# A change to a kernel

A Trainium2 kernel in Tile for eight cores. Each change is traced through the code before it is run; then its result is given, and at the end why.

## The inputs

From the reference program:

~~~python
kernel_name = 'mk_seq_preln_d1_jaxref_r4_95ad8f'
~~~

The reference program's inputs, by name, type and shape, before any split over the cores:

~~~text
L0_attn_hidden_states: bfloat16 [1, 2048, 512]
L0_attn_Wq: bfloat16 [512, 512]
L0_attn_Wk: bfloat16 [512, 512]
L0_attn_Wv: bfloat16 [512, 512]
L0_attn_Wb: bfloat16 [512, 8]
L0_attn_conv_q: bfloat16 [512, 4]
L0_attn_conv_k: bfloat16 [512, 4]
L0_attn_conv_v: bfloat16 [512, 4]
L0_attn_norm_w: bfloat16 [64]
L0_attn_Wo: bfloat16 [512, 512]
L0_ffn_gate_w: bfloat16 [16, 512]
L0_ffn_expert_up_w: bfloat16 [16, 704, 512]
L0_ffn_expert_down_w: bfloat16 [16, 512, 352]
L0_ffn_shared_up_w: bfloat16 [1408, 512]
L0_ffn_shared_down_w: bfloat16 [512, 704]
~~~

## The kernel

This version passes the check below.

~~~python
from concourse import mybir
import concourse.bass as bass
AF = mybir.ActivationFunctionType
OP = mybir.AluOpType
AX = mybir.AxisListType
BF = mybir.dt.bfloat16
F32 = mybir.dt.float32
I32 = mybir.dt.int32
G8 = [list(range(8))]
ALL = ("core_a", "core_b", "hbm")
CAP = 96
ROUNDS = (256 + CAP - 1) // CAP
def input_shard_spec():
    return {
        "L0_attn_hidden_states": (None, ALL, None),
        "L0_attn_conv_q": (ALL, None),
        "L0_attn_conv_k": (ALL, None),
        "L0_attn_conv_v": (ALL, None),
        "L0_ffn_expert_up_w": (ALL, None, None),
        "L0_ffn_expert_down_w": (ALL, None, None),
        "L0_ffn_shared_down_w": (None, ALL),
    }
def kernel(tc, ins, outs):
    nc = tc.nc
    x_d = ins["L0_attn_hidden_states"]
    out_d = outs[0]
    pid = nc.sync.partition_id()
    nosync = mybir.DependencyInfo(mybir.DependencyClass.NoSync, mybir.DependencyReason.DATA)
    cp = tc.sbuf_pool(name="const", bufs=1)
    with cp as cp, tc.sbuf_pool(name="keep", bufs=1) as kp, tc.psum_pool(name="psum", bufs=8) as pp:
        def ps(shape, dt=F32):
            return pp.tile(shape, dt, name="ps", tag="ps")
        flip = [0]
        def evac(out, in_):
            flip[0] ^= 1
            if flip[0]:
                return nc.scalar.copy(out, in_)
            return nc.vector.tensor_copy(out, in_)
        def after(inst, *earlier):
            for e in earlier:
                tc.add_manual_dep(inst.ins, e.ins.name, nosync, reason="issue order")
            return inst
        def warm(n, rhs):
            pd = ps([128, 512])
            for _ in range(n):
                nc.tensor.matmul(pd[:], onesb[:], rhs, start=True, stop=True)
        def exchange(pairs, stream, **kw):
            outs_ = [o for o, _, _ in pairs]
            with tc.collective(replica_groups=G8, shared_outs=outs_, sems=len(pairs), stream=stream) as cc:
                for sem, (o, i, pat) in zip(cc.sems, pairs):
                    kind = "rearrange" if "S" in pat.split("->")[0] else "repeat"
                    n = cc.remote_dma_broadcast_einops(o, i, remote_sem=sem, **{kind: pat})
                    cc.wait_inc(sem, n, acquire=[o])
        onesb = cp.tile([128, 128], BF, name="onesb")
        nc.gpsimd.memset(onesb[:], 1.0)
        ident = cp.tile([128, 128], BF, name="ident")
        nc.gpsimd.affine_select(
            out=ident[:], in_=onesb[:], compare_op=OP.is_equal, fill=0.0, base=0, pattern=[[-1, 128]], channel_multiplier=1
        )
        zer = cp.tile([128, 512], BF, name="zer")
        nc.vector.memset(zer[:], 0.0)
        nc.scalar.preload_act_table_set("natural_log_exp_and_others")
        eps5 = cp.tile([128, 1], F32, name="eps5")
        nc.gpsimd.memset(eps5[:], 1e-5)
        epso = cp.tile([128, 1], F32, name="epso")
        nc.gpsimd.memset(epso[:], 0.04096e-6)
        mlow = cp.tile([128, 128], BF, name="mlow")
        nc.gpsimd.memset(mlow[:], -1.0)
        nc.gpsimd.affine_select(
            out=mlow[:], in_=mlow[:], compare_op=OP.is_gt, fill=0.0, base=0, pattern=[[-1, 128]], channel_multiplier=1
        )
        mup = cp.tile([128, 128], BF, name="mup")
        nc.gpsimd.affine_select(
            out=mup[:], in_=onesb[:], compare_op=OP.is_ge, fill=0.0, base=0, pattern=[[1, 128]], channel_multiplier=-1
        )
        mupx = cp.tile([128, 128], BF, name="mupx")
        nc.gpsimd.affine_select(
            out=mupx[:], in_=onesb[:], compare_op=OP.is_gt, fill=0.0, base=0, pattern=[[1, 128]], channel_multiplier=-1
        )
        mlow64 = cp.tile([128, 64], BF, name="mlow64")
        id64 = cp.tile([128, 64], BF, name="id64")
        for lo in (0, 64):
            sl = slice(lo, lo + 64)
            nc.gpsimd.tensor_copy(mlow64[sl, :], mlow[sl, sl])
            nc.gpsimd.tensor_copy(id64[sl, :], ident[sl, sl])
        bones = cp.tile([128, 128], BF, name="bones")
        nc.gpsimd.memset(bones[:], 0.0)
        nc.gpsimd.memset(bones[0:64, 0:64], 1.0)
        nc.gpsimd.memset(bones[64:128, 64:128], 1.0)
        iota = cp.tile([128, CAP], F32, name="iota")
        nc.gpsimd.iota(iota[:], pattern=[[1, CAP]], base=1, channel_multiplier=0, allow_small_or_imprecise_dtypes=True)
        iotab = cp.tile([128, CAP], BF, name="iotab")
        nc.gpsimd.tensor_copy(iotab[:], iota[:])
        def newton_rsqrt(pool, y, v, shape):
            ti = pool.tile(shape, I32, name="nwt_i")
            t = pool.tile(shape, F32, name="nwt_t")
            nc.vector.tensor_scalar(ti[:], v.bitcast(I32), 1, None, OP.arith_shift_right)
            nc.vector.tensor_scalar(y.bitcast(I32), ti[:], -1, 0x5F3759DF, OP.mult, OP.add)
            for _ in range(3):
                nc.vector.scalar_tensor_tensor(t[:], y, -0.5, y, OP.mult, OP.mult)
                nc.vector.tensor_tensor(t[:], t[:], v, OP.mult)
                nc.vector.scalar_tensor_tensor(y, t[:], 1.5, y, OP.add, OP.mult)
        def exp_rsqrt(pool, y, v, shape, add, nm):
            t = pool.tile(shape, F32, name="lnt" + nm)
            nc.scalar.activation(t[:], v, AF.Ln, bias=add)
            return nc.scalar.activation(y, t[:], AF.Exp, scale=-0.5)
        def layernorm(pool, dst, src, nm):
            st = pool.tile([128, 2, 6], F32, name="st" + nm)
            mv = pool.tile([128, 2, 2], F32, name="mv" + nm)
            rs = pool.tile([128, 2, 2], F32, name="rs" + nm)
            for t in range(2):
                nc.vector.bn_stats(st[:, t, :], src[:, t, :])
                nc.vector.bn_aggr(mv[:, t, :], st[:, t, :])
            exp_rsqrt(pool, rs[:, :, 0], mv[:, :, 1], [128, 2], eps5[:], nm)
            nc.vector.scalar_tensor_tensor(rs[:, :, 1], mv[:, :, 0], -1.0, rs[:, :, 0], OP.mult, OP.mult)
            for t in range(2):
                nc.vector.tensor_scalar(dst[:, t, :], src[:, t, :], rs[:, t, 0:1], rs[:, t, 1:2], OP.mult, OP.add)
        def transpose_x(dst, src):
            for k2 in range(2):
                pt = ps([128, 2, 256], BF)
                for k in range(2):
                    for t in range(2):
                        kc = k2 * 2 + k
                        nc.tensor.transpose(
                            pt[:, k, t * 128 : t * 128 + 128], src[:, t, kc * 128 : kc * 128 + 128], ident[:]
                        )
                evac(dst[:, k2 * 2 : k2 * 2 + 2, :], pt[:])
        x_s = kp.tile([128, 2, 512], BF, name="x_s")
        wo = kp.tile([128, 8, 512], BF, name="wo")
        upT = kp.tile([128, 4, 2, 704], BF, name="upT")
        dnT = kp.tile([128, 2, 3, 512], BF, name="dnT")
        suT = kp.tile([128, 4, 2, 88], BF, name="suT")
        sdT = kp.tile([88, 512], BF, name="sdT")
        gT = kp.tile([128, 4, 16], BF, name="gT")
        suA = kp.tile([128, 8, 4, 2, 88], BF, name="suA")
        sdA = kp.tile([88, 8, 512], BF, name="sdA")
        kv = kp.tile([128, 8, 256], BF, name="kv")
        q = kp.tile([64, 8, 256], BF, name="q")
        beta = kp.tile([128, 8, 2], F32, name="beta")
        nwf = kp.tile([128, 1], F32, name="nwf")
        dkv = kp.tile([128, 4, 128], BF, name="dkv")
        dq = kp.tile([64, 4, 64], BF, name="dq")
        o_s = kp.tile([128, 8, 128], BF, name="o_s")
        o_r = kp.tile([128, 8, 128], BF, name="o_r")
        rows = [(0, 128), (128, 128), (256, 96), (352, 128), (480, 128), (608, 96)]
        with tc.sbuf_pool(name="raw", bufs=1) as rp:
            nc.sync.dma_start(out=x_s[:], in_=x_d[0].rearrange("(t p) d -> p t d", p=128))
            wk = rp.tile([128, 4, 512], BF, name="wk")
            wv = rp.tile([128, 4, 512], BF, name="wv")
            wq = rp.tile([128, 4, 512], BF, name="wq")
            wb = rp.tile([128, 4, 8], BF, name="wb")
            nc.scalar.dma_start(out=wk[:], in_=ins["L0_attn_Wk"][:, :].rearrange("(k p) c -> p k c", p=128))
            nc.sync.dma_start(out=wv[:], in_=ins["L0_attn_Wv"][:, :].rearrange("(k p) c -> p k c", p=128))
            nc.scalar.dma_start(out=wq[:], in_=ins["L0_attn_Wq"][:, :].rearrange("(k p) c -> p k c", p=128))
            nc.sync.dma_start(out=wb[:], in_=ins["L0_attn_Wb"][:, :].rearrange("(k p) c -> p k c", p=128))
            cvb = rp.tile([128, 2, 4], BF, name="cvb")
            nc.sync.dma_start(out=cvb[0:64, 0, :], in_=ins["L0_attn_conv_k"][:, :])
            nc.sync.dma_start(out=cvb[64:128, 0, :], in_=ins["L0_attn_conv_v"][:, :])
            nc.sync.dma_start(out=cvb[0:64, 1, :], in_=ins["L0_attn_conv_q"][:, :])
            gw = rp.tile([16, 512], BF, name="gw")
            nc.sync.dma_start(out=gw[:], in_=ins["L0_ffn_gate_w"][:, :])
            su_r = rp.tile([88, 2, 512], BF, name="su_r")
            sd_r = rp.tile([128, 4, 88], BF, name="sd_r")
            for i in range(2):
                nc.sync.dma_start(out=su_r[:, i, :], in_=ins["L0_ffn_shared_up_w"][bass.ds(pid * 88 + i * 704, 88), :])
            nc.sync.dma_start(out=sd_r[:], in_=ins["L0_ffn_shared_down_w"][:, :].rearrange("(c p) i -> p c i", p=128))
            up_r = rp.tile([128, 2, 6, 512], BF, name="up_r")
            dn_r = rp.tile([128, 2, 4, 352], BF, name="dn_r")
            for e in range(2):
                upw = ins["L0_ffn_expert_up_w"][e]
                for i, gu in ((0, 0), (3, 352)):
                    nc.sync.dma_start(
                        out=up_r[:, e, i : i + 2, :], in_=upw[gu : gu + 256, :].rearrange("(c p) d -> p c d", p=128)
                    )
                    nc.sync.dma_start(out=up_r[0:96, e, i + 2, :], in_=upw[gu + 256 : gu + 352, :])
                nc.sync.dma_start(
                    out=dn_r[:, e, :, :], in_=ins["L0_ffn_expert_down_w"][e].rearrange("(c p) i -> p c i", p=128)
                )
            nwb = rp.tile([128, 1], BF, name="nwb")
            for b in range(2):
                nc.sync.dma_start(
                    out=nwb[b * 64 : b * 64 + 64, :], in_=ins["L0_attn_norm_w"][:].rearrange("(p o) -> p o", o=1)
                )
            warm(16, zer[:])
            xn = rp.tile([128, 2, 512], BF, name="xn")
            layernorm(rp, xn, x_s, "a")
            xnT = rp.tile([128, 4, 256], BF, name="xnT")
            transpose_x(xnT, xn)
            wkv = rp.tile([128, 4, 8, 2, 64], BF, name="wkv")
            nc.vector.tensor_copy(wkv[:, :, :, 0, :], wk[:].rearrange("p k (h d) -> p k h d", d=64))
            nc.vector.tensor_copy(wkv[:, :, :, 1, :], wv[:].rearrange("p k (h d) -> p k h d", d=64))
            kv_s = rp.tile([128, 8, 256], BF, name="kv_s")
            q_s = rp.tile([64, 8, 256], BF, name="q_s")
            b_s = rp.tile([128, 8, 2], F32, name="b_s")
            pb = ps([128, 2, 8])
            for t in range(2):
                for kc in range(4):
                    nc.tensor.matmul(
                        pb[:, t, :], xnT[:, kc, t * 128 : t * 128 + 128], wb[:, kc, :], start=kc == 0, stop=kc == 3
                    )
            bt = rp.tile([128, 8, 2], F32, name="bt")
            i_bt = nc.scalar.activation(bt[:], pb[:].rearrange("p t h -> p h t"), AF.Exp, scale=-1.0)
            after(nc.scalar.preload_act_table_set("silu_and_others"), i_bt)
            nc.vector.tensor_scalar(bt[:], bt[:], 1.0, None, OP.add)
            nc.vector.reciprocal(b_s[:], bt[:])
            for h2 in range(4):
                p1 = ps([128, 2, 256])
                for i in range(2):
                    h = h2 * 2 + i
                    for kc in range(4):
                        nc.tensor.matmul(
                            p1[:, i, :],
                            wkv[:, kc, h, :, :].rearrange("p i d -> p (i d)"),
                            xnT[:, kc, :],
                            start=kc == 0,
                            stop=kc == 3,
                        )
                evac(kv_s[:, h2 * 2 : h2 * 2 + 2, :], p1[:])
            for h2 in range(4):
                p1 = ps([64, 2, 256])
                for i in range(2):
                    h = h2 * 2 + i
                    for kc in range(4):
                        i_pq = nc.tensor.matmul(
                            p1[:, i, :], wq[:, kc, h * 64 : h * 64 + 64], xnT[:, kc, :], start=kc == 0, stop=kc == 3
                        )
                evac(q_s[:, h2 * 2 : h2 * 2 + 2, :], p1[:])
            pat = "R p S f -> S p R f"
            exchange([(kv[:], kv_s[:], pat), (q[:], q_s[:], pat), (beta[:], b_s[:], pat)], "attn")
            cvf = rp.tile([128, 2, 4], F32, name="cvf")
            nc.vector.tensor_copy(cvf[:, 0, :], cvb[:, 0, :])
            nc.vector.tensor_copy(cvf[0:64, 1, :], cvb[0:64, 1, :])
            for i in range(4):
                nc.vector.tensor_scalar(dkv[:, i, :], ident[:], cvf[:, 0, i : i + 1], None, OP.mult)
                nc.vector.tensor_scalar(dq[:, i, :], ident[0:64, 0:64], cvf[0:64, 1, i : i + 1], None, OP.mult)
            for i in range(2):
                pt = ps([128, 4, 88], BF)
                for kc in range(4):
                    after(nc.tensor.transpose(pt[:, kc, :], su_r[:, i, kc * 128 : kc * 128 + 128], ident[0:88, 0:88]), i_pq)
                evac(suT[:, :, i, :], pt[:])
            pt = ps([88, 512], BF)
            for j in range(4):
                after(nc.tensor.transpose(pt[:, j * 128 : j * 128 + 128], sd_r[:, j, :], ident[:]), i_pq)
            evac(sdT[:], pt[:])
            exchange(
                [
                    (
                        suA[:].rearrange("p r k g i -> p r (k g i)"),
                        suT[:].rearrange("p k g i -> p (k g i)"),
                        "R p f -> S p R f",
                    ),
                    (sdA[:], sdT[:], "R p f -> S p R f"),
                ],
                "shared",
            )
            pt = ps([128, 4, 16], BF)
            for kc in range(4):
                after(nc.tensor.transpose(pt[:, kc, :], gw[:, kc * 128 : kc * 128 + 128], ident[0:16, 0:16]), i_pq)
            evac(gT[:], pt[:])
            for e in range(2):
                for i, (r0, rn) in enumerate(rows):
                    pt = ps([128, 4, 128], BF)
                    for kc in range(4):
                        after(nc.tensor.transpose(
                            pt[:, kc, 0:rn], up_r[0:rn, e, i, kc * 128 : kc * 128 + 128], ident[0:rn, 0:rn]
                        ), i_pq)
                    evac(upT[:, :, e, r0 : r0 + rn], pt[:, :, 0:rn])
                for c in range(3):
                    rn = rows[c][1]
                    pt = ps([128, 512], BF)
                    for j in range(4):
                        after(nc.tensor.transpose(
                            pt[0:rn, j * 128 : j * 128 + 128], dn_r[:, e, j, c * 128 : c * 128 + rn], ident[:]
                        ), i_pq)
                    evac(dnT[0:rn, e, c, :], pt[0:rn, :])
            nc.vector.tensor_scalar(nwf[:], nwb[:], 8.0, None, OP.mult)
        kvf = kv[:].rearrange("p r f -> p (r f)")
        qf = q[:].rearrange("p r f -> p (r f)")
        bet = beta[:].rearrange("p r t -> p (r t)")
        with tc.sbuf_pool(name="delta", bufs=1, reuse_waits="tile") as dp:
            for b in range(2):
                nc.sync.dma_start(
                    out=wo[b * 64 : b * 64 + 64, :, :], in_=ins["L0_attn_Wo"][:, :].rearrange("(h v) c -> v h c", v=64)
                )
            Sall = dp.tile([64, 17, 64], BF, name="Sall")
            T = [dict() for _ in range(4)]
            def tl(g, nm, shape, dt=BF, bufs=1):
                T[g][nm] = t = dp.tile(shape, dt, name=f"{nm}{g}", bufs=bufs)
                return t
            def st_conv(g):
                t0 = g * 512
                kvc = tl(g, "kvc", [128, 512])
                qc = tl(g, "qc", [64, 512])
                for src, dg, dst, M in ((kvf, dkv, kvc, 128), (qf, dq, qc, 64)):
                    pc = ps([M, 512])
                    for i in (3, 2, 1, 0):
                        s = 3 - i
                        lo = s if g == 0 else 0
                        nc.tensor.matmul(
                            pc[:, lo:512], dg[:, i, :], src[:, t0 + lo - s : t0 + 512 - s], start=i == 3, stop=i == 0
                        )
                    T[g]["silu"] = nc.scalar.activation(dst[:], pc[:], AF.Silu)
            shr = {}
            def st_ksq(g):
                kvc = T[g]["kvc"]
                ksq = tl(g, "ksq", [64, 512])
                nc.vector.tensor_tensor(ksq[:], kvc[0:64, :], kvc[0:64, :], OP.mult)
                if g == 0:
                    shr["pss"] = ps([128, 16])
                for j in range(4):
                    n = g * 4 + j
                    nc.tensor.matmul(
                        shr["pss"][:, n : n + 1], ksq[:, j * 128 : j * 128 + 128], onesb[0:64, 0:1], start=True, stop=True
                    )
            sc = dp.tile([128, 4, 16], F32, name="sc")
            def st_scal(g):
                if g:
                    return
                nc.vector.tensor_scalar(sc[:, 0, :], shr["pss"][:], 1e-6, None, OP.add)
                newton_rsqrt(dp, sc[:, 1, :], sc[:, 0, :], [128, 16])
                nc.vector.tensor_tensor(sc[:, 2, :], sc[:, 1, :], bet, OP.mult)
                nc.vector.tensor_tensor(sc[:, 3, :], sc[:, 2, :], sc[:, 1, :], OP.mult)
            def dg(g, lo=0, hi=128):
                return sc[lo:hi, 3, g * 4 : g * 4 + 4].unsqueeze(2).broadcast_to([hi - lo, 4, 64])
            def st_g(g):
                kvc = T[g]["kvc"]
                pg = T[g]["pg"] = ps([128, 2, 4, 64])
                for j in range(4):
                    h0, h1 = (slice(j * 128 + h * 64, j * 128 + h * 64 + 64) for h in range(2))
                    nc.tensor.matmul(pg[0:64, 0, j, :], kvc[0:64, h0], kvc[0:64, h0], start=True, stop=True)
                    nc.tensor.matmul(pg[64:128, 0, j, :], kvc[0:64, h1], kvc[0:64, h1], start=True, stop=True)
                    nc.tensor.matmul(pg[64:128, 1, j, :], kvc[0:64, h1], kvc[0:64, h0], start=True, stop=True)
            def st_mt(g):
                kvc, qc = T[g]["kvc"], T[g]["qc"]
                pm = ps([128, 4, 128])
                for j in range(4):
                    sl = slice(j * 128, j * 128 + 128)
                    nc.tensor.matmul(pm[:, j, :], kvc[0:64, sl], qc[:, sl], start=True, stop=True)
                MT = tl(g, "MT", [128, 4, 128])
                nc.vector.tensor_tensor(MT[:], pm[:], mup[:].unsqueeze(1).broadcast_to([128, 4, 128]), OP.mult)
            def st_n(g):
                nmask = tl(g, "nmask", [128, 4, 64])
                eng = nc.gpsimd if g > 1 else nc.vector
                eng.tensor_tensor(nmask[:], mlow64[:].unsqueeze(1).broadcast_to([128, 4, 64]), dg(g), OP.mult)
                P = tl(g, "P", [128, 4, 64], bufs=2)
                N21 = tl(g, "N21", [128, 4, 64])
                pg = T[g]["pg"]
                nc.vector.tensor_tensor(P[:], pg[:, 0], nmask[:], OP.mult)
                nc.vector.scalar_tensor_tensor(N21[64:128], pg[64:128, 1], -1.0, dg(g, 64, 128), OP.mult, OP.mult)
            TTf = dp.tile([128, 16, 128], BF, name="TTf")
            nc.gpsimd.memset(TTf[64:128, :, 0:64], 0.0)
            H = (slice(0, 64), slice(64, 128))
            def st_tr(g):
                kvc = T[g]["kvc"]
                pk = ps([128, 4, 128], BF)
                for j in range(4):
                    nc.tensor.transpose(pk[:, j, :], kvc[:, j * 128 : j * 128 + 128], ident[:])
                kvt = tl(g, "kvt", [128, 4, 128])
                nc.scalar.copy(kvt[:], pk[:])
            def st_rv(g):
                kvt = T[g]["kvt"]
                RV = tl(g, "RV", [128, 4, 128])
                eb = sc[:, 2, g * 4 : g * 4 + 4].unsqueeze(2).broadcast_to([128, 4, 64])
                nc.gpsimd.tensor_tensor(RV[:, :, 0:64], kvt[:, :, 64:128], eb, OP.mult)
                nc.gpsimd.tensor_tensor(RV[:, :, 64:128], kvt[:, :, 0:64], dg(g), OP.mult)
            def st_qse(g):
                qse = tl(g, "qse", [128, 2, 128])
                qc4 = T[g]["qc"][:].rearrange("p (r b t) -> p r b t", r=2, b=2)
                for b in range(2):
                    nc.scalar.activation(
                        qse[b * 64 : b * 64 + 64, :, :], qc4[:, :, b, :], AF.Square, scale=float(0.04096**0.5)
                    )
            def st_nt(g):
                P = T[g]["P"]
                PT = tl(g, "PT", [128, 4, 64], bufs=2)
                TT = tl(g, "TT", [128, 4, 64], bufs=2)
                pn = ps([128, 4, 64], BF)
                for j in range(4):
                    for h in H:
                        nc.tensor.transpose(pn[h, j, :], P[h, j, :], ident[h, h])
                nc.scalar.copy(PT[:], pn[:])
                nc.vector.tensor_tensor(TT[:], pn[:], id64[:].unsqueeze(1).broadcast_to([128, 4, 64]), OP.add)
            def st_sq(lv):
                def f(g):
                    P, PT = T[g]["P"], T[g]["PT"]
                    P2 = tl(g, "P", [128, 4, 64], bufs=2)
                    pa = ps([128, 4, 64])
                    for j in range(4):
                        for h in H:
                            nc.tensor.matmul(pa[h, j, :], PT[h, j, :], P[h, j, :], start=True, stop=True)
                    nc.scalar.copy(P2[:], pa[:])
                    if lv < 5:
                        PT2 = tl(g, "PT", [128, 4, 64], bufs=2)
                        pa = ps([128, 4, 64])
                        for j in range(4):
                            for h in H:
                                nc.tensor.matmul(pa[h, j, :], P[h, j, :], PT[h, j, :], start=True, stop=True)
                        if g < 3:
                            nc.scalar.copy(PT2[:], pa[:])
                        else:
                            nc.vector.tensor_copy(PT2[:], pa[:])
                return f
            def st_tt(lv):
                def f(g):
                    P, TT = T[g]["P"], T[g]["TT"]
                    if lv < 5:
                        TT2 = tl(g, "TT", [128, 4, 64], bufs=2)
                    pa = ps([128, 4, 64])
                    for j in range(4):
                        for h in H:
                            nc.tensor.matmul(pa[h, j, :], P[h, j, :], TT[h, j, :], start=True, stop=True)
                    if lv < 5:
                        nc.vector.tensor_tensor(TT2[:], pa[:], TT[:], OP.add)
                    else:
                        for h in H:
                            nc.vector.tensor_tensor(TTf[h, g * 4 : g * 4 + 4, h], pa[h], TT[h], OP.add)
                return f
            def st_x(g):
                TT, N21 = TTf[:, g * 4 : g * 4 + 4, :], T[g]["N21"]
                T11 = tl(g, "T11", [64, 4, 64])
                X = tl(g, "X", [64, 4, 64])
                pt = ps([64, 4, 64], BF)
                for j in range(4):
                    nc.tensor.transpose(pt[:, j, :], TT[0:64, j, 0:64], ident[0:64, 0:64])
                px = ps([64, 4, 64])
                for j in range(4):
                    nc.tensor.matmul(px[:, j, :], N21[64:128, j, :], TT[64:128, j, 64:128], start=True, stop=True)
                nc.scalar.copy(T11[:], pt[:])
                nc.vector.tensor_copy(X[:], px[:])
            def st_t21(g):
                T11, X = T[g]["T11"], T[g]["X"]
                px = ps([64, 4, 64])
                for j in range(4):
                    nc.tensor.matmul(px[:, j, :], T11[:, j, :], X[:, j, :], start=True, stop=True)
                nc.scalar.copy(TTf[0:64, g * 4 : g * 4 + 4, 64:128], px[:])
            def st_u(g):
                RV = T[g]["RV"]
                UW = tl(g, "UW", [128, 4, 128])
                pu = ps([128, 4, 128])
                for j in range(4):
                    nc.tensor.matmul(pu[:, j, :], TTf[:, g * 4 + j, :], RV[:, j, :], start=True, stop=True)
                nc.scalar.copy(UW[:], pu[:])
            def st_ab(g):
                UW, kvt, MT, qc = T[g]["UW"], T[g]["kvt"], T[g]["MT"], T[g]["qc"]
                pab = ps([64, 4, 2, 64])
                for j in range(4):
                    nc.tensor.matmul(pab[:, j, 0, :], UW[:, j, 64:128], kvt[:, j, 0:64], start=True, stop=True)
                    nc.tensor.matmul(pab[:, j, 1, :], kvt[:, j, 0:64], UW[:, j, 0:64], start=True, stop=True)
                AT = tl(g, "AT", [64, 4, 64])
                Bn = tl(g, "Bn", [64, 4, 64], F32)
                nc.vector.tensor_tensor(
                    AT[:], ident[0:64, 0:64].unsqueeze(1).broadcast_to([64, 4, 64]), pab[:, :, 0, :], OP.subtract
                )
                nc.scalar.copy(Bn[:], pab[:, :, 1, :])
                pqt = ps([64, 4, 128])
                for j in range(4):
                    nc.tensor.matmul(pqt[:, j, :], UW[:, j, 64:128], MT[:, j, :], start=True, stop=True)
                Qt = tl(g, "Qt", [64, 4, 128])
                nc.vector.tensor_tensor(Qt[:], qc[:].rearrange("p (j t) -> p j t", j=4), pqt[:], OP.subtract)
            def st_chain(g):
                AT, Bn = T[g]["AT"], T[g]["Bn"]
                for j in range(4):
                    n = g * 4 + j
                    if n == 0:
                        nc.vector.tensor_copy(Sall[:, 1, :], Bn[:, 0, :])
                    elif n < 15:
                        pS = ps([64, 64])
                        nc.tensor.matmul(pS[:], AT[:, j, :], Sall[:, n, :], start=True, stop=True)
                        nc.vector.tensor_tensor(Sall[:, n + 1, :], pS[:], Bn[:, j, :], OP.add)
            def st_o(g):
                UW, MT, Qt, qse = T[g]["UW"], T[g]["MT"], T[g]["Qt"], T[g]["qse"]
                po = ps([128, 2, 128])
                for j in range(4):
                    n = g * 4 + j
                    o = po[(j % 2) * 64 : (j % 2) * 64 + 64, j // 2, :]
                    nc.tensor.matmul(o, UW[:, j, 0:64], MT[:, j, :], start=True, stop=n == 0)
                    if n > 0:
                        nc.tensor.matmul(o, Sall[:, n, :], Qt[:, j, :], start=False, stop=True)
                if g == 0:
                    after(nc.scalar.preload_act_table_set("natural_log_exp_and_others"), T[3]["silu"])
                osq = tl(g, "osq", [128, 2, 128])
                nc.scalar.activation(osq[:], po[:], AF.Square)
                pn2 = ps([128, 2, 128])
                nc.tensor.matmul(pn2[:], bones[:], qse[:], start=True, stop=False)
                nc.tensor.matmul(pn2[:], bones[:], osq[:], start=False, stop=True)
                osc = tl(g, "osc", [128, 2, 128], F32)
                exp_rsqrt(dp, osc[:], pn2[:], [128, 2, 128], epso[:], f"o{g}")
                nc.vector.scalar_tensor_tensor(o_s[:, g * 2 : g * 2 + 2, :], po[:], nwf[:], osc[:], OP.mult, OP.mult)
            stages = [st_conv, st_ksq, st_g, st_mt, st_tr, st_scal, st_n, st_nt, st_rv]
            for lv in range(1, 6):
                stages += [st_sq(lv), st_tt(lv)]
            stages += [st_x, st_t21, st_u, st_qse, st_ab, st_chain, st_o]
            pre = stages.index(st_scal)
            for g in range(4):
                for f in stages[:pre]:
                    f(g)
            for f in stages[pre:]:
                for g in range(4):
                    f(g)
            exchange([(o_r[:], o_s[:], pat)], "attn")
            warm(2, o_s[:, 4:8, :].rearrange("p r t -> p (r t)"))
        with tc.sbuf_pool(name="moe", bufs=1, reuse_waits="tile") as mp, tc.sbuf_pool(
            name="moew", bufs=3, reuse_waits="tile"
        ) as wp:
            x1 = mp.tile([128, 2, 512], F32, name="x1")
            for b in range(2):
                pw = ps([128, 512])
                for h in range(8):
                    nc.tensor.matmul(
                        pw[:], o_r[b * 64 : b * 64 + 64, h, :], wo[b * 64 : b * 64 + 64, h, :], start=h == 0, stop=h == 7
                    )
                nc.vector.tensor_tensor(x1[:, b, :], pw[:], x_s[:, b, :], OP.add)
            xn2 = mp.tile([128, 2, 512], BF, name="xn2")
            layernorm(mp, xn2, x1, "b")
            xn2T = mp.tile([128, 4, 256], BF, name="xn2T")
            transpose_x(xn2T, xn2)
            lg = ps([128, 2, 16])
            for t in range(2):
                for kc in range(4):
                    nc.tensor.matmul(
                        lg[:, t, :], xn2T[:, kc, t * 128 : t * 128 + 128], gT[:, kc, :], start=kc == 0, stop=kc == 3
                    )
            mx = mp.tile([128, 2], F32, name="mx")
            nc.vector.tensor_reduce(mx[:], lg[:], AX.X, OP.max)
            ex = mp.tile([128, 2, 16], F32, name="ex")
            nc.vector.tensor_tensor(ex[:], lg[:], mx[:].unsqueeze(2).broadcast_to([128, 2, 16]), OP.subtract)
            i_exp = nc.scalar.activation(ex[:], ex[:], AF.Exp)
            after(nc.scalar.preload_act_table_set("silu_and_others"), i_exp)
            gs = mp.tile([128, 2, 8], F32, name="gs")
            nc.gpsimd.memset(gs[:], -1.0)
            nc.vector.tensor_reduce(gs[:, :, 0:4], ex[:].rearrange("p t (g k) -> p t g k", g=4), AX.X, OP.max)
            m8 = mp.tile([128, 2, 8], F32, name="m8")
            for t in range(2):
                nc.vector.max(m8[:, t, :], gs[:, t, :])
            gm = mp.tile([128, 2, 4], F32, name="gm")
            nc.vector.tensor_tensor(gm[:], gs[:, :, 0:4], m8[:, :, 1:2].broadcast_to([128, 2, 4]), OP.is_ge)
            mk = mp.tile([128, 2, 16], F32, name="mk")
            nc.vector.tensor_tensor(
                mk[:].rearrange("p t (g k) -> p t g k", g=4),
                ex[:].rearrange("p t (g k) -> p t g k", g=4),
                gm[:].unsqueeze(3).broadcast_to([128, 2, 4, 4]),
                OP.mult,
            )
            m8b = mp.tile([128, 2, 8], F32, name="m8b")
            for t in range(2):
                nc.vector.max(m8b[:, t, :], mk[:, t, :])
            sel = mp.tile([128, 2, 16], F32, name="sel")
            nc.vector.tensor_tensor(sel[:], mk[:], m8b[:, :, 3:4].broadcast_to([128, 2, 16]), OP.is_ge)
            selb = mp.tile([128, 2, 16], BF, name="selb")
            nc.vector.tensor_copy(selb[:], sel[:])
            ppos = ps([128, 3, 16])
            nc.tensor.matmul(ppos[:, 0, :], mupx[:], selb[:, 0, :], start=True, stop=True)
            nc.tensor.matmul(ppos[:, 1, :], onesb[:], selb[:, 0, :], start=True, stop=False)
            nc.tensor.matmul(ppos[:, 1, :], mupx[:], selb[:, 1, :], start=False, stop=True)
            nc.tensor.matmul(ppos[:, 2, :], onesb[:], selb[:, 0, :], start=True, stop=False)
            nc.tensor.matmul(ppos[:, 2, :], onesb[:], selb[:, 1, :], start=False, stop=True)
            posm = mp.tile([128, 2, 16], F32, name="posm")
            nc.vector.scalar_tensor_tensor(posm[:], ppos[:, 0:2, :], 1.0, sel[:], OP.add, OP.mult)
            posb = mp.tile([128, 2, 16], BF, name="posb")
            nc.vector.tensor_copy(posb[:], posm[:])
            cw = mp.tile([128, 2, 16], F32, name="cw")
            ws = mp.tile([128, 2, 2], F32, name="ws")
            def gate_weights():
                nc.vector.tensor_tensor(cw[:], sel[:], mk[:], OP.mult)
                nc.vector.tensor_reduce(ws[:, :, 0], cw[:], AX.X, OP.add)
                nc.vector.tensor_reduce(ws[:, :, 1], ex[:], AX.X, OP.add)
                nc.vector.scalar_tensor_tensor(ws[:, :, 0], ws[:, :, 1], 1e-20, ws[:, :, 0], OP.mult, OP.add)
                nc.vector.reciprocal(ws[:, :, 1], ws[:, :, 0])
                nc.vector.tensor_tensor(cw[:], cw[:], ws[:, :, 1:2].broadcast_to([128, 2, 16]), OP.mult)
            cmax = mp.tile([128, 1], F32, name="cmax")
            cnt_s = mp.tile([1, 8], F32, name="cnt_s")
            cnt_r = mp.tile([1, 8, 8], F32, name="cnt_r")
            over_f = mp.tile([1, 1], F32, name="over_f")
            over = mp.tile([1, 1], I32, name="over")
            Sel = mp.tile([128, 2, 2, 8, CAP], BF, name="Sel")
            XS = [mp.tile([128, 8, 4 * CAP], BF, name=f"XS{i}") for i in range(2)]
            XR = [mp.tile([128, 8, 4, CAP], BF, name=f"XR{i}") for i in range(2)]
            Y = [mp.tile([CAP, 8, 512], BF, name=f"Y{i}") for i in range(2)]
            YR = [mp.tile([CAP, 8, 512], BF, name=f"YR{i}") for i in range(2)]
            SelW = mp.tile([128, 2, 2, 8, CAP], BF, name="SelW")
            SWT = mp.tile([CAP, 2, 8, 2, 128], BF, name="SWT")
            aS = mp.tile([88, 8, 256], BF, name="aS")
            def build_sel(dst, i, pos):
                for b in range(2):
                    nc.vector.tensor_tensor(
                        dst[:, b, i, :, :],
                        iotab[:].unsqueeze(1).broadcast_to([128, 8, CAP]),
                        pos[:, b, i::2].unsqueeze(2).broadcast_to([128, 8, CAP]),
                        OP.is_equal,
                    )
            def build_selw(dst, i, pos):
                for b in range(2):
                    for S in range(8):
                        e = 2 * S + i
                        nc.gpsimd.tensor_scalar(
                            dst[:, b, i, S, :],
                            iotab[:],
                            pos[:, b, e : e + 1],
                            cw[:, b, e : e + 1],
                            OP.is_equal,
                            OP.mult,
                        )
            def gather(i):
                xs4 = XS[i][:].rearrange("p s (k c) -> p s k c", k=4)
                for half in range(2):
                    for kc in range(4):
                        pgt = ps([128, 4, CAP])
                        for b in range(2):
                            nc.tensor.matmul(
                                pgt[:],
                                xn2[:, b, kc * 128 : kc * 128 + 128],
                                Sel[:, b, i, half * 4 : half * 4 + 4, :],
                                start=b == 0,
                                stop=b == 1,
                            )
                        evac(xs4[:, half * 4 : half * 4 + 4, kc, :], pgt[:])
            def send_x(i, stream):
                exchange([(XR[i][:].rearrange("p r k c -> p r (k c)"), XS[i][:], pat)], stream)
            silus = []
            def expert(i):
                aT = wp.tile([128, 3, 8 * CAP], BF, name="aT", bufs=2)
                for half in range(2):
                    for c in range(3):
                        r0, rn = rows[c]
                        pg = ps([128, 4, CAP])
                        pu = ps([128, 4, CAP])
                        for pq, off in ((pg, 0), (pu, 352)):
                            for kc in range(4):
                                nc.tensor.matmul(
                                    pq[0:rn, :, :],
                                    upT[:, kc, i, off + r0 : off + r0 + rn],
                                    XR[i][:, half * 4 : half * 4 + 4, kc, :],
                                    start=kc == 0,
                                    stop=kc == 3,
                                )
                        sg = wp.tile([128, 4, CAP], BF, name="sg")
                        nc.scalar.activation(sg[0:rn], pg[0:rn], AF.Silu)
                        a_ = aT[0:rn, c, half * 4 * CAP : (half + 1) * 4 * CAP].rearrange("p (r s) -> p r s", r=4)
                        nc.vector.tensor_tensor(a_, pu[0:rn], sg[0:rn], OP.mult)
                    for r in range(half * 4, half * 4 + 4):
                        py = ps([CAP, 512])
                        for c in range(3):
                            rn = rows[c][1]
                            nc.tensor.matmul(
                                py[:], aT[0:rn, c, r * CAP : r * CAP + CAP], dnT[0:rn, i, c, :], start=c == 0, stop=c == 2
                            )
                        evac(Y[i][:, r, :], py[:])
            def send_y(i, stream):
                exchange([(YR[i][:], Y[i][:], pat)], stream)
            def build_swt(i):
                for S4 in range(0, 8, 4):
                    pt = ps([CAP, 4, 2, 128], BF)
                    for S in range(4):
                        for b in range(2):
                            nc.tensor.transpose(pt[:, S, b, :], SelW[:, b, i, S4 + S, :], ident[:])
                    evac(SWT[:, i, S4 : S4 + 4, :, :], pt[:])
            def shared_up(c0, c1):
                for c in range(c0, c1):
                    pg = ps([88, 2, 256])
                    for g_ in range(2):
                        for kc in range(4):
                            nc.tensor.matmul(
                                pg[:, g_, :], suA[:, c, kc, g_, :], xn2T[:, kc, :], start=kc == 0, stop=kc == 3
                            )
                    sg = wp.tile([88, 256], BF, name="sgs")
                    a = nc.scalar.activation(sg[:], pg[:, 0, :], AF.Silu)
                    tc.add_manual_dep(a.ins, i_exp.ins.name, nosync, reason="one table switch")
                    nc.vector.tensor_tensor(aS[:, c, :], pg[:, 1, :], sg[:], OP.mult)
            shared_up(0, 4)
            build_sel(Sel, 0, posb)
            gather(0)
            send_x(0, "x0")
            build_sel(Sel, 1, posb)
            gather(1)
            send_x(1, "x1")
            shared_up(4, 8)
            gate_weights()
            nc.vector.tensor_reduce(cmax[:], ppos[:, 2, :], AX.X, OP.max)
            nc.vector.tensor_copy(cnt_s[:], cmax[0:1, :].broadcast_to([1, 8]))
            exchange([(cnt_r[:], cnt_s[:], "R p f -> S p R f")], "cnt")
            nc.vector.tensor_reduce(over_f[:], cnt_r[:], AX.XY, OP.max)
            nc.vector.tensor_copy(over[:], over_f[:])
            for i in range(2):
                build_selw(SelW, i, posm)
            expert(0)
            send_y(0, "x0")
            for i in range(2):
                build_swt(i)
            expert(1)
            send_y(1, "x1")
            ov = nc.values_load(over[0:1, 0:1], min_val=0, max_val=256)
            pos_r = mp.tile([128, 2, 16], F32, name="pos_r")
            ROUND_IF = ROUNDS > 1
            def combine(extra):
                pys = [ps([128, 512]) for _ in range(2)]
                if extra:
                    for b in range(2):
                        for c in range(8):
                            nc.tensor.matmul(
                                pys[b][:], aS[:, c, b * 128 : b * 128 + 128], sdA[:, c, :], start=c == 0, stop=False
                            )
                for i in range(2):
                    for b in range(2):
                        for S in range(8):
                            nc.tensor.matmul(
                                pys[b][:],
                                SWT[:, i, S, b, :],
                                YR[i][:, S, :],
                                start=not extra and i == 0 and S == 0,
                                stop=i == 1 and S == 7,
                            )
                for b in range(2):
                    nc.vector.tensor_tensor(x1[:, b, :], pys[b][:], x1[:, b, :], OP.add)
            y = mp.tile([128, 2, 512], BF, name="y")
            fin = mp.tile([128, 2, 8, 512], BF, name="fin")
            combine(True)
            if ROUND_IF:
                with tc.If(ov > CAP):
                    for rd in range(1, ROUNDS):
                        nc.vector.tensor_scalar(pos_r[:], posm[:], -float(CAP * rd), None, OP.add)
                        nc.vector.tensor_copy(posb[:], pos_r[:])
                        for i in range(2):
                            build_sel(Sel, i, posb)
                            gather(i)
                            send_x(i, f"x{i}")
                            build_selw(SelW, i, pos_r)
                            build_swt(i)
                        for i in range(2):
                            expert(i)
                            send_y(i, f"x{i}")
                        combine(False)
            for b in range(2):
                nc.vector.tensor_copy(y[:, b, :], x1[:, b, :])
                exchange([(fin[:, b, :, :], y[:, b, :], "R p f -> S p R f")], f"f{b}")
                nc.sync.dma_start(
                    out=out_d[0].rearrange("(r b p) d -> b p r d", b=2, p=128)[b], in_=fin[:, b, :, :]
                )
~~~

## The check

Each version is built for the chip and then run in the instruction-level simulator with its race detector on. The run must end, and the outputs must be finite and agree with the reference within bounds. A version can fail by a data race, a semaphore race, a deadlock, NaN or inf, wrong values, a read of memory that it has not written, or a refusal by the build. The simulator fills memory that was never written with NaN and refuses most reads of bytes that still belong to an earlier tile. Tile gives a tile its slot at its first write; tiles of one tag take their slots in the order in which the code first writes them, while other ready work may be reordered; a deadlock over slots is found when the kernel is built.

## Change 1, to the kernel above

~~~diff
--- before.py
+++ after.py
@@ -100,9 +100,9 @@
                 nc.vector.scalar_tensor_tensor(t[:], y, -0.5, y, OP.mult, OP.mult)
                 nc.vector.tensor_tensor(t[:], t[:], v, OP.mult)
                 nc.vector.scalar_tensor_tensor(y, t[:], 1.5, y, OP.add, OP.mult)
-        def exp_rsqrt(pool, y, v, shape, add, nm):
+        def exp_rsqrt(pool, y, v, shape, add, nm, scale=1.0):
             t = pool.tile(shape, F32, name="lnt" + nm)
-            nc.scalar.activation(t[:], v, AF.Ln, bias=add)
+            nc.scalar.activation(t[:], v, AF.Ln, bias=add, scale=scale)
             return nc.scalar.activation(y, t[:], AF.Exp, scale=-0.5)
         def layernorm(pool, dst, src, nm):
             st = pool.tile([128, 2, 6], F32, name="st" + nm)
@@ -287,39 +287,40 @@
             def tl(g, nm, shape, dt=BF, bufs=1):
                 T[g][nm] = t = dp.tile(shape, dt, name=f"{nm}{g}", bufs=bufs)
                 return t
-            def st_conv(g):
+            def st_conv(g, nm, src, dg_, M):
                 t0 = g * 512
-                kvc = tl(g, "kvc", [128, 512])
-                qc = tl(g, "qc", [64, 512])
-                for src, dg, dst, M in ((kvf, dkv, kvc, 128), (qf, dq, qc, 64)):
-                    pc = ps([M, 512])
-                    for i in (3, 2, 1, 0):
-                        s = 3 - i
-                        lo = s if g == 0 else 0
-                        nc.tensor.matmul(
-                            pc[:, lo:512], dg[:, i, :], src[:, t0 + lo - s : t0 + 512 - s], start=i == 3, stop=i == 0
-                        )
-                    T[g]["silu"] = nc.scalar.activation(dst[:], pc[:], AF.Silu)
+                dst = tl(g, nm, [M, 512])
+                pc = ps([M, 512])
+                for i in (3, 2, 1, 0):
+                    s = 3 - i
+                    lo = s if g == 0 else 0
+                    nc.tensor.matmul(
+                        pc[:, lo:512], dg_[:, i, :], src[:, t0 + lo - s : t0 + 512 - s], start=i == 3, stop=i == 0
+                    )
+                T[g]["silu"] = nc.scalar.activation(dst[:], pc[:], AF.Silu)
+            def st_kvc(g):
+                st_conv(g, "kvc", kvf, dkv, 128)
+            def st_qc(g):
+                st_conv(g, "qc", qf, dq, 64)
             shr = {}
             def st_ksq(g):
                 kvc = T[g]["kvc"]
                 ksq = tl(g, "ksq", [64, 512])
                 nc.vector.tensor_tensor(ksq[:], kvc[0:64, :], kvc[0:64, :], OP.mult)
-                if g == 0:
-                    shr["pss"] = ps([128, 16])
-                for j in range(4):
-                    n = g * 4 + j
+                if g % 2 == 0:
+                    shr["pss"] = ps([128, 8])
+                for j in range(4):
+                    n = g % 2 * 4 + j
                     nc.tensor.matmul(
                         shr["pss"][:, n : n + 1], ksq[:, j * 128 : j * 128 + 128], onesb[0:64, 0:1], start=True, stop=True
                     )
             sc = dp.tile([128, 4, 16], F32, name="sc")
             def st_scal(g):
-                if g:
-                    return
-                nc.vector.tensor_scalar(sc[:, 0, :], shr["pss"][:], 1e-6, None, OP.add)
-                newton_rsqrt(dp, sc[:, 1, :], sc[:, 0, :], [128, 16])
-                nc.vector.tensor_tensor(sc[:, 2, :], sc[:, 1, :], bet, OP.mult)
-                nc.vector.tensor_tensor(sc[:, 3, :], sc[:, 2, :], sc[:, 1, :], OP.mult)
+                w = slice(g * 4, g * 4 + 8)
+                nc.vector.tensor_scalar(sc[:, 0, w], shr["pss"][:], 1e-6, None, OP.add)
+                newton_rsqrt(dp, sc[:, 1, w], sc[:, 0, w], [128, 8])
+                nc.vector.tensor_tensor(sc[:, 2, w], sc[:, 1, w], bet[:, w], OP.mult)
+                nc.vector.tensor_tensor(sc[:, 3, w], sc[:, 2, w], sc[:, 1, w], OP.mult)
             def dg(g, lo=0, hi=128):
                 return sc[lo:hi, 3, g * 4 : g * 4 + 4].unsqueeze(2).broadcast_to([hi - lo, 4, 64])
             def st_g(g):
@@ -340,7 +341,7 @@
                 nc.vector.tensor_tensor(MT[:], pm[:], mup[:].unsqueeze(1).broadcast_to([128, 4, 128]), OP.mult)
             def st_n(g):
                 nmask = tl(g, "nmask", [128, 4, 64])
-                eng = nc.gpsimd if g > 1 else nc.vector
+                eng = nc.gpsimd if g % 2 else nc.vector
                 eng.tensor_tensor(nmask[:], mlow64[:].unsqueeze(1).broadcast_to([128, 4, 64]), dg(g), OP.mult)
                 P = tl(g, "P", [128, 4, 64], bufs=2)
                 N21 = tl(g, "N21", [128, 4, 64])
@@ -367,8 +368,8 @@
                 qse = tl(g, "qse", [128, 2, 128])
                 qc4 = T[g]["qc"][:].rearrange("p (r b t) -> p r b t", r=2, b=2)
                 for b in range(2):
-                    nc.scalar.activation(
-                        qse[b * 64 : b * 64 + 64, :, :], qc4[:, :, b, :], AF.Square, scale=float(0.04096**0.5)
+                    nc.gpsimd.tensor_tensor(
+                        qse[b * 64 : b * 64 + 64, :, :], qc4[:, :, b, :], qc4[:, :, b, :], OP.mult
                     )
             def st_nt(g):
                 P = T[g]["P"]
@@ -457,46 +458,87 @@
                     nc.tensor.matmul(pqt[:, j, :], UW[:, j, 64:128], MT[:, j, :], start=True, stop=True)
                 Qt = tl(g, "Qt", [64, 4, 128])
                 nc.vector.tensor_tensor(Qt[:], qc[:].rearrange("p (j t) -> p j t", j=4), pqt[:], OP.subtract)
-            def st_chain(g):
+            def st_chain(g, j):
                 AT, Bn = T[g]["AT"], T[g]["Bn"]
-                for j in range(4):
-                    n = g * 4 + j
-                    if n == 0:
-                        nc.vector.tensor_copy(Sall[:, 1, :], Bn[:, 0, :])
-                    elif n < 15:
-                        pS = ps([64, 64])
-                        nc.tensor.matmul(pS[:], AT[:, j, :], Sall[:, n, :], start=True, stop=True)
-                        nc.vector.tensor_tensor(Sall[:, n + 1, :], pS[:], Bn[:, j, :], OP.add)
+                n = g * 4 + j
+                if n % 8 == 0:
+                    shr["pS"] = ps([64, 8, 64])
+                if n == 0:
+                    nc.vector.tensor_copy(Sall[:, 1, :], Bn[:, 0, :])
+                elif n < 15:
+                    pS = shr["pS"][:, n % 8, :]
+                    nc.tensor.matmul(pS, AT[:, j, :], Sall[:, n, :], start=True, stop=True)
+                    nc.vector.tensor_tensor(Sall[:, n + 1, :], pS, Bn[:, j, :], OP.add)
             def st_o(g):
-                UW, MT, Qt, qse = T[g]["UW"], T[g]["MT"], T[g]["Qt"], T[g]["qse"]
-                po = ps([128, 2, 128])
+                UW, MT, Qt = T[g]["UW"], T[g]["MT"], T[g]["Qt"]
+                po = T[g]["po"] = ps([128, 2, 128])
                 for j in range(4):
                     n = g * 4 + j
                     o = po[(j % 2) * 64 : (j % 2) * 64 + 64, j // 2, :]
                     nc.tensor.matmul(o, UW[:, j, 0:64], MT[:, j, :], start=True, stop=n == 0)
                     if n > 0:
                         nc.tensor.matmul(o, Sall[:, n, :], Qt[:, j, :], start=False, stop=True)
+                osq = tl(g, "osq", [128, 2, 128])
+                nc.scalar.activation(osq[:], po[:], AF.Square, scale=float(0.04096**-0.5))
+            def st_on(g):
+                qse, osq, po = T[g]["qse"], T[g]["osq"], T[g]["po"]
                 if g == 0:
                     after(nc.scalar.preload_act_table_set("natural_log_exp_and_others"), T[3]["silu"])
-                osq = tl(g, "osq", [128, 2, 128])
-                nc.scalar.activation(osq[:], po[:], AF.Square)
                 pn2 = ps([128, 2, 128])
                 nc.tensor.matmul(pn2[:], bones[:], qse[:], start=True, stop=False)
                 nc.tensor.matmul(pn2[:], bones[:], osq[:], start=False, stop=True)
                 osc = tl(g, "osc", [128, 2, 128], F32)
-                exp_rsqrt(dp, osc[:], pn2[:], [128, 2, 128], epso[:], f"o{g}")
-                nc.vector.scalar_tensor_tensor(o_s[:, g * 2 : g * 2 + 2, :], po[:], nwf[:], osc[:], OP.mult, OP.mult)
-            stages = [st_conv, st_ksq, st_g, st_mt, st_tr, st_scal, st_n, st_nt, st_rv]
-            for lv in range(1, 6):
-                stages += [st_sq(lv), st_tt(lv)]
-            stages += [st_x, st_t21, st_u, st_qse, st_ab, st_chain, st_o]
-            pre = stages.index(st_scal)
-            for g in range(4):
-                for f in stages[:pre]:
-                    f(g)
-            for f in stages[pre:]:
-                for g in range(4):
-                    f(g)
+                exp_rsqrt(dp, osc[:], pn2[:], [128, 2, 128], epso[:], f"o{g}", 0.04096)
+                nc.vector.scalar_tensor_tensor(
+                    o_s[:, g * 2 : g * 2 + 2, :], po[:], nwf[:], osc[:], OP.mult, OP.mult
+                )
+            def calls(a):
+                b = a + 1
+                c = []
+                def add(f, *gs):
+                    c.extend((f, g) for g in gs)
+                add(st_kvc, a, b)
+                add(st_ksq, a, b)
+                add(st_g, a, b)
+                add(st_scal, a)
+                add(st_qc, a)
+                add(st_n, a, b)
+                add(st_qc, b)
+                add(st_nt, a, b)
+                fill = {1: (st_tr, a), 2: (st_tr, b), 3: (st_mt, a), 4: (st_mt, b)}
+                for lv in range(1, 6):
+                    add(st_sq(lv), a, b)
+                    add(st_tt(lv), a, b)
+                    if lv in fill:
+                        c.append(fill[lv])
+                    if lv == 3:
+                        add(st_rv, a, b)
+                        add(st_qse, a, b)
+                add(st_x, a, b)
+                add(st_t21, a, b)
+                add(st_u, a, b)
+                add(st_ab, a)
+                c.append((lambda g: st_chain(g, 0), a))
+                c.append((lambda g: st_chain(g, 1), a))
+                add(st_ab, b)
+                c.append((lambda g: st_chain(g, 2), a))
+                c.append((lambda g: st_chain(g, 3), a))
+                c.append((lambda g: st_chain(g, 0), b))
+                add(st_o, a)
+                c.append((lambda g: st_chain(g, 1), b))
+                add(st_on, a)
+                c.append((lambda g: st_chain(g, 2), b))
+                c.append((lambda g: st_chain(g, 3), b))
+                add(st_o, b)
+                add(st_on, b)
+                return c
+            OFFSET = 12
+            c0, c1 = calls(0), calls(2)
+            for k in range(len(c0) + OFFSET):
+                if k < len(c0):
+                    c0[k][0](c0[k][1])
+                if k >= OFFSET:
+                    c1[k - OFFSET][0](c1[k - OFFSET][1])
             exchange([(o_r[:], o_s[:], pat)], "attn")
             warm(2, o_s[:, 4:8, :].rearrange("p r t -> p (r t)"))
         with tc.sbuf_pool(name="moe", bufs=1, reuse_waits="tile") as mp, tc.sbuf_pool(
~~~

### Trace

1. The hunks, in order.
 - `exp_rsqrt` gains `scale=1.0`, passed to the Ln activation.
 - `st_conv` is split into `st_kvc` and `st_qc`; each allocates one of `kvc{g}`, `qc{g}` and one `ps` tile.
 - `st_ksq` and `st_scal`: `pss` becomes [128,8] per pair of groups; `sc` is written through `w = slice(g*4, g*4+8)`; the `nwt_i` and `nwt_t` tags are allocated twice.
 - `st_n`: the engine is picked by `g % 2`.
 - `st_qse`: two ScalarE squares become GpSimd `tensor_tensor`, without the 0.04096 factor.
 - `st_chain(g, j)`: one [64,8,64] `pS` bank per eight steps.
 - `st_o` is split into `st_o` and `st_on`; `po` is kept in `T`; `osq` has scale 0.04096^-0.5.
 - The schedule: `calls(0)` and `calls(2)` interleaved at `OFFSET = 12`.

2. Call indices, counted from `calls`: kvc 0,1; ksq 2,3; g 4,5; scal 6; qc a 7; n 8,9; qc b 10; nt 11,12; level 1 at 13-16; tr a 17; level 2 at 18-21; tr b 22; level 3 at 23-26; mt a 27; rv 28,29; qse 30,31; level 4 at 32-35; mt b 36; level 5 at 37-40; x 41,42; t21 43,44; u 45,46; ab a 47; chain a0, a1 at 48,49; ab b 50; a2, a3 at 51,52; b0 53; o a 54; b1 55; on a 56; b2, b3 at 57,58; o b 59; on b 60. That is 61 calls, and `c1[m]` runs at k = m+12, after `c0[k]`.

3. Does any stage read a `T` entry not yet set? `st_mt(a)` at 27 follows qc a at 7; mt b at 36 follows qc b at 10. `st_rv` at 28,29 follows tr at 17 and 22, and scal at 6. `st_n` at 8 follows scal and `pg` at 4. `st_ab` at 47 and 50 follows MT, u and kvt. `st_on` at 56 follows qse at 30 and `osq` at 54. Within a level, sq of each group precedes its tt, as `T[g]["P"]` requires. All entries exist.

4. Can the two streams overwrite `shr["pss"]`? The first is made at k=2 (g=0), filled by g=0 in columns 0-3 and g=1 in 4-7, and read at k=6. The second is made by `c1[2]` at k=14, filled at k=15, and read at k=18. `st_ksq(1)` at k=3 still sees the first. For g=2, `w` is 8:16, eight columns against `pss`'s eight and `bet[:, w]`'s eight. Every `pss` column is written before the whole tile is read. The lifetimes are disjoint.

5. The same question for `shr["pS"]`. c0's chain calls run at k=48,49,51,52,53,55,57,58. c1's first chain is `c1[48]` at k=60, with g=2, j=0, n=8, so `n % 8 == 0` renews the tile there. c0's last use is n=7 at k=58, which writes `Sall[:, 8, :]`, the very slice that n=8 reads. The margin is two calls, and it holds. n=0 writes no `pS` slice and none is read; n=15 does nothing; c1's calls go on with n=9..14 on the second tile.

6. Is sharing one bank among eight steps sound? [64,8,64] fp32 is 8*64*4 = 2048 bytes per partition, one bank. Each matmul is `start=True, stop=True`, so nothing accumulates across steps. The Trainium skill's PSUM page says that `first_mm` clears bits and not data, so earlier slices survive. Could TensorE write slice n+1 while VectorE reads slice n? The matmul for n+1 reads `Sall[:, n+1, :]`, which that VectorE add writes, so it waits for the read to finish. No collision is open.

7. Slots of tag "ps", eight in all. Early peak: c1 holds `pss` (k=14-18) and two `pg` (16,17 until 20,21), while c0 runs sq, tt and tr with a tile or two each; about five or six. Late: c0 holds `pS` from 49 to 58 and `po` from 54 to 56, plus `pn2`; c1 at k=54 is in `st_x` with `pt` and `px`. That is again under eight. At k=60 the live tiles are `po` of b, `pn2` and c1's tiles. Does any long holder need a later tile first? `po` needs `pn2`, which needs only one further slot; `pS` needs c0's `st_ab` outputs, whose tiles are freed by ScalarE or VectorE reads. No cycle forms.

8. SBUF tags. `nwt_i` and `nwt_t` with bufs=1 are taken by scal(0), then scal(2); the second waits for VectorE readers issued earlier, so it does not block itself. `P`, `PT` and `TT` keep bufs=2, with the same order per group. The other names are allocated once per group. Growth is nil.

9. `st_qse` on GpSimd: `qc4[:, :, b, :]` is [64,2,128] bf16 in SBUF, both inputs start at partition 0, and the output starts at 0 or 64. No PSUM operand appears. For b=1 the output lies 64 partitions above the inputs. Is that shift refused? The GPSIMD page describes ordinary work as each core on its native 16 partitions; it names no rule that input and output start alike, and the removed ScalarE form made the same shift. GpSimd's earlier calls in this kernel keep matching partitions, so this access is new and stays the main uncertainty. `qc` comes from ScalarE and is ordered by Tile; `qse` is read by TensorE, also ordered.

10. Arithmetic of the norm. Before: Ln(0.04096*sum q² + sum o² + epso). Now `pn2` = sum q² + sum o²/0.04096, and Ln takes 0.04096*`pn2` + epso, since ACTIVATE computes func(scale*in+bias). The two are equal. bf16 `osq` is about 24 times larger, with the same relative rounding. `layernorm` receives scale 1.0.

11. Table sets. The preload at `st_on(0)`, k=56, depends on `T[3]["silu"]`, which is last set by qc at `c1[10]`, k=22, the last Silu in code order. The ScalarE page lists cheap functions as filler in every set, and the removed `qse` Square ran while the silu set was active, so `osq`'s Square ahead of the preload is no new demand.

12. `po` accumulation: each j issues its start matmul and then, if n > 0, its `Sall` matmul. At k=54 `Sall` 1-3 come from a0-a2; at k=59 n=4..7 come from calls up to 57. The j=2 start in j=0's quadrants comes after j=0's group in code order. `po` is then read by ScalarE and later by VectorE, with no write between. `st_conv` with g=0 still writes all 512 columns first, because i=3 gives s=0.

13. Weighing: every shared handle is renewed only after its last use, the slots suffice, and the formula is unchanged. The riskiest new access is GpSimd's write of `qse[64:128]` from partitions 0-63; its equal input starts and SBUF operands leave nothing that the stated rules refuse. The closest ordering is `pS` renewed at k=60 after k=58, closed by `if n % 8 == 0` and the offset. A pass is expected.

Verdict before the run: it passes the check (chance of passing: 83 in 100).

### Result

The version passed the check.

## Why change 1 passed

A near version read memory that it had not written, or went out of bounds:

~~~text
concourse.bass_interp.WorkerFailure: Worker process crashed during simulation: 1 (exit code 1), 2 (exit code 1), 3 (exit code 1), 4 (exit code 1), 5 (exit code 1), 6 (exit code 1), 7 (exit code 1), 8 (exit code 1)
Worker 1 raised RuntimeError: Attempt to read data for sbuf tensor Sall_502 (id: 59) accessed memory that's potentially conflicting with
- wk_158 (line 148, id: 36)
(The other workers' errors are in this exception's `raised`, and on stderr.)
~~~

From that version to this one:

~~~diff
--- before.py
+++ after.py
@@ -533,5 +533,5 @@
                 add(st_on, b)
                 return c
-            OFFSET = 8
+            OFFSET = 12
             c0, c1 = calls(0), calls(2)
             for k in range(len(c0) + OFFSET):
~~~

The place most easily broken is the link between the two interleaved streams: `st_chain` at n=8 reads `Sall[:, 8, :]`, and only n=7, in the other stream, writes it through `Sall[:, n + 1, :]`. In `calls`, n=7 is entry 58 and the pair's first chain call is entry 48. With `OFFSET = 12`, n=8 is traced at k=60, two trips after n=7 at k=58, so Tile records the write before the read and orders them.

With `OFFSET = 8`, n=8 comes at k=56, while n=6 and n=7 come at k=57 and 58. The read of slice 8 is traced before any write of it. No dependency on n=7's add can be made, and the slice still holds what the closed `raw` pool left. That fits the message: reading `Sall_502` touches memory "potentially conflicting with" `wk_158`. The message does not name the slice, but slice 8 is likely, because it is the only one whose write and read the offset swaps.

At 8 the same call also renews `shr["pS"]` before n=6 and n=7, though slices 0, 6 and 7 are disjoint. The deciding rule comes from the code and the message: Tile orders a read only behind writes traced earlier. Since `c0[k]` runs before `c1[k - OFFSET]`, 10 would be the smallest sound offset here; not run.

On a chip. No chip run of this version is shown, and a pass in the simulator leaves that open.

The trace in hindsight. The forecast was right. Step 5 decided it: n=7 at k=58 writes "the very slice that n=8 reads" at k=60, and the margin of two calls recounts correctly.

Step 11 is false where it calls the k=22 conv "the last Silu in code order": `shared_up` and `expert` issue `AF.Silu` later. It is only the last in the delta stages, and a second `silu_and_others` preload precedes the later ones, so the conclusion stands.

The pass settles, for the build and simulator, step 9's doubt about GpSimd writing `qse[64:128]` from partitions 0-63, and step 7's estimated slot count, which was not a full tally. Step 13 ranks that GpSimd write first and names the `pS` renewal as the closest ordering; the near version failed in the same n=8 call, but at its read of `Sall`, the link that step 5 names, and not at the renewal.

To carry over. When two call lists are interleaved by an offset, find each value that one list writes and the other reads, and check that the write is traced before the read, since Tile orders a read only behind writes already traced.
